# A change to a kernel

A Trainium2 kernel in raw Bass. Each change is traced through the code before it is run; then its result is given, and at the end why.

## The inputs

From the reference program:

~~~python
kernel_name = 'mk_cond_resid_d2_seqx_r4_108ae1'
~~~

The reference program's inputs, by name, type and shape:

~~~text
x: float32 [8, 256, 1024]
condB_coeff: float32 [8]
itok_B_6_15: int32 [8]
mask_Bx4096x4096_ik1: int32 [8, 1024, 1024]
L0_cond_W: float32 [1024, 1024]
L0_cond_b: float32 [1024]
L1_cond_base_weight: float32 [1024, 1024]
L1_cond_base_bias: float32 [1024]
L1_cond_lora_A_w: float32 [32, 16, 1024]
L1_cond_lora_B_w: float32 [32, 1024, 16]
~~~

## The kernel

This version passes the check below. Parts that the changes do not touch are left out, as marked.

~~~python
from contextlib import ExitStack
import concourse.bass as bass
from concourse import mybir
F32 = mybir.dt.float32
F32R = mybir.dt.float32r
I32 = mybir.dt.int32
ALU = mybir.AluOpType
ACT = mybir.ActivationFunctionType
P = 128
Q = 32
HALF = 512
def two_layer_kernel(nc, x, coeff, ids, mask, W0, b0, W1, b1, lora_a, lora_b, out):
    NB, S, D = x.shape
    NL, R, _ = lora_a.shape
    KT = D // P
    TG = HALF // P
    ST = S // P
    NS = NB * KT
    MS = 4
    WS = 3
    W0S = 3
    W1S = 3
    assert (NB, S, D, R) == (8, 256, 1024, 16) and NB * R == P
    Z0, L1B, HB, TB = 0, 4, 6, (5, 7)
# ... lines 25 to 34 left out
    WR = R + D + R
    EDGES = (0, 352, 696, D + R)
    ZB = ((0, 2, 3), (1, 6, 7))
    number = {u[:3]: n for n, u in enumerate(units)}
    def w1_place(c):
        return c if c < 3 else (c - 3) % 2
    def w1_last(c):
        return c - 3 if c < 5 else c - 2
    def copied(u):
        return sum(v[0] == "w0" for v in units[:u + 1])
    def parted(u):
        return sum(v[0] in ("w1", "a", "b") for v in units[:u + 1])
    def x_split(b, g):
        return 4 + 2 * (b - 1) + 2 - g
    def first_split(st, g):
        return 2 * st + g + 1
    def first_lo_split(st, g):
        return 2 * g + st + 1
    def l1_bank(n):
        if n < KT:
            return TB[0] if n == 0 else L1B
        return L1B + n % 2
    def z_cut(b, j):
        g = j if b % 2 == 0 else 2 - j
        lo, hi = EDGES[g], EDGES[g + 1]
        if b % 2 == 0:
            skip = R if j == 0 else 0
            return slice(lo, hi), slice(skip, hi - lo), slice(lo + skip - R, hi - R), slice(0, R)
        end = hi - R if j == 0 else hi
        return slice(R + lo, R + hi), slice(0, end - lo), slice(lo, end), slice(hi - lo - R, hi - lo)
    def sums_before(b):
        return 4 + 6 * (b - 1) if b else 0
    def moves_before(b):
        return 2 + 3 * (b - 1) if b else 0
    def stores_before(b):
        return 2 + 3 * (b - 1) if b else 0
    LAST = ((0, 0), (1, 0), (0, 1), (0, 2), (1, 1), (1, 2))
    HELD = ((1, 1), (1, 2))
    def sum_at(b, t):
        return LAST[t] if b == NB - 1 else divmod(t, 3)
    def h_hi_before(b):
        return 3 + 2 * (b - 1) if b else 0
    with ExitStack() as ctx:
        def sb(name, shape, dt=F32):
            return ctx.enter_context(nc.sbuf_tensor(name, shape, dt))
        def sem(name):
            return ctx.enter_context(nc.semaphore(name))
# ... lines 82 to 84 left out
        whi = sb("whi", [P, WS, KT, P], F32R)
        wlo = sb("wlo", [P, WS, KT, P], F32R)
        wm = sb("wm", [P, MS, D])
        xraw_at = nc.sbuf_base
        xraw = sb("xraw", [P, S // Q, S])
        xrows = nc.alloc_sbuf_tensor_at("xrows", [P, ST, D], F32, offset=xraw_at)
        xt_at = nc.sbuf_base
        xt = sb("xt", [P, TG, S])
        zeros = nc.alloc_sbuf_tensor_at("zeros", [P, HALF], F32R, offset=xt_at)
        xhl_at = nc.sbuf_base
        xhl = sb("xhl", [P, 2, KT, 2 * S], F32R)
        w0raw = nc.alloc_sbuf_tensor_at("w0raw", [P, W0S, D], F32, offset=xhl_at + KT * 2 * S * 4)
        bsort = nc.alloc_sbuf_tensor_at("bsort", [P, KT, P], F32, offset=xhl_at + KT * 2 * S * 4 + W0S * D * 4)
        yhl = sb("yhl", [P, 2, 2 * S], F32R)
        ysum_at = nc.sbuf_base
        ysum = sb("ysum", [P, 2, S])
        b0row = nc.alloc_sbuf_tensor_at("b0row", [KT, P], F32, offset=ysum_at)
        zst_at = nc.sbuf_base
        zst = sb("zst", [P, ST, D])
        w1raw = [nc.alloc_sbuf_tensor_at(f"w1raw{s}", [P, KT, P], F32, offset=zst_at + s * 4096 if s < 2 else xt_at) for s in range(W1S)]
        braw_at = nc.sbuf_base
        braw = sb("braw", [P, D])
        h_rows = nc.alloc_sbuf_tensor_at("h_rows", [Q, ST, P], F32, offset=braw_at)
        bt_at = nc.sbuf_base
        bt = sb("bt", [P, D], F32R)
        araw = nc.alloc_sbuf_tensor_at("araw", [P, D], F32, offset=bt_at)
        ht = sb("ht", [P, S], F32R)
        at = sb("at", [P, KT, 2 * P], F32R)
# ... lines 113 to 117 left out
        ident = sb("ident", [P, P])
        b0col = sb("b0col", [P, KT])
# ... lines 120 to 124 left out
        ps = ctx.enter_context(nc.psum_tensor("ps", [P, 8, HALF], F32))
# ... lines 126 to 146 left out
        b0_turned = sem("b0_turned")
        b0_moved = sem("b0_moved")
# ... lines 149 to 156 left out
        x_hi = sem("x_hi")
        x_lo = sem("x_lo")
        first_made = sem("first_made")
        first_hi = sem("first_hi")
        first_lo = sem("first_lo")
        w_made = sem("w_made")
        w_hi = sem("w_hi")
        w_lo = sem("w_lo")
        l1_done = sem("l1_done")
        y_half = sem("y_half")
        y_made = sem("y_made")
        y_hi = sem("y_hi")
        y_lo = sem("y_lo")
        l2_done = sem("l2_done")
# ... lines 171 to 180 left out
        def part_views(u, part):
            kind, c, h, bank = units[u]
            src = ps[:, bank, :]
            if kind == "w1":
                return (w1hi, w1lo)[part][:, c, R + h * HALF:R + (h + 1) * HALF], src
            if kind == "a":
                dst = at[:, 4 * h:4 * h + 4, :].rearrange("p k (b two r) -> p k b two r", b=NB, two=2)
                return dst[:, :, :, part, :], src.rearrange("p (k b r) -> p k b r", k=4, b=NB)
            dst = bhl[:, part, :].rearrange("p (m o) -> p o m", o=KT)[:, 4 * h:4 * h + 4, :]
            return dst, src.rearrange("p (o m) -> p o m", o=4)
        @block.sync
        def _(sp):
            def load_mask(n):
                b, c = divmod(n, KT)
                s = n % MS
                if n >= MS:
                    sp.wait_ge(w_lo, n - MS + 1)
                src = mask[b].rearrange("(p k) o -> p k o", k=KT)[:, :, c * P:(c + 1) * P]
                dst = wm[:, s, :].bitcast(I32).rearrange("p (k o) -> p k o", k=KT)
                sp.dma_start(dst, src).then_inc(mask_in[s], 16)
            def load_x(b):
                if b == 1:
                    sp.wait_ge(unit_turned, number["x", 1, 1] + 1)
                else:
                    sp.wait_ge(x_turned, 2 * (b - 1))
                for r in range(S // Q):
                    src = x[b, r * Q:(r + 1) * Q, :].rearrange("q (a f) -> a q f", f=S)
                    sp.dma_start(xraw[:, r, :], src).then_inc(x_in, 16)
            def load_rows(st):
                sp.dma_start(xrows[:, st, :], x[0, st * P:(st + 1) * P, :]).then_inc(rows_in[st], 16)
            def load_b0():
                sp.dma_start(b0row[:, :], b0.rearrange("(c p) -> c p", p=P)).then_inc(b0_in, 16)
            def load_b1():
                sp.dma_start(b1raw[:, :], b1.rearrange("(e o) -> e o", e=1)).then_inc(b1_in, 16)
            def load_w0(c):
                s = c % W0S
                if c >= W0S:
                    sp.wait_ge(unit_turned, number["w0", c - W0S, 1] + 1)
                sp.dma_start(w0raw[:, s, :], W0[c * P:(c + 1) * P, :]).then_inc(w0_in[c], 16)
            def load_w1(c):
                if c == 2:
                    sp.wait_ge(unit_turned, number["w0", 1, 0] + 1)
                elif c > 2:
                    sp.wait_ge(unit_turned, number["w1", w1_last(c), 1] + 1)
                src = W1.rearrange("(m p) k -> p m k", p=P)[:, :, c * P:(c + 1) * P]
                sp.dma_start(w1raw[w1_place(c)][:, :, :], src).then_inc(w1_in[c], 16)
            def read_names(adapters):
                return [sp.value_load(id_row[0:1, e:e + 1], min_val=0, max_val=NL - 1) for e in adapters]
            def load_a(adapters):
                for e in adapters:
                    src = lora_a[bass.ds(names[e], 1)].rearrange("e r d -> (e r) d")
                    sp.dma_start(araw[e * R:(e + 1) * R, :], src).then_inc(a_in, 16)
            def load_b(adapters):
                for e in adapters:
                    src = lora_b[bass.ds(names[e], 1)].rearrange("e (p o) r -> (e p) (o r)", p=P)
                    sp.dma_start(braw[:, e * P:(e + 1) * P], src).then_inc(b_in, 16)
            def move_bias():
                sp.wait_ge(consts_set, 3)
                sp.wait_ge(bias_hi, 1)
                sp.dma_start(bt[80:81, :].bitcast(F32), b1hi[:, :].bitcast(F32)).then_inc(bias_moved, 16)
                sp.wait_ge(bias_lo, 1)
                sp.dma_start(bt[81:82, :].bitcast(F32), b1lo[:, :].bitcast(F32)).then_inc(bias_moved, 16)
            def load_bt(b):
                if b == 0:
                    sp.wait_ge(parts_lo, parted(number["b", 0, 1]))
                else:
                    sp.wait_ge(z_done, sums_before(b))
                rows = slice(b * R, (b + 1) * R)
                for r in range(0, 80, R):
                    sp.dma_start(bt[r:r + R, :].bitcast(F32), bhl[rows, 0, :].bitcast(F32)).then_inc(bt_in, 16)
                sp.dma_start(bt[96:96 + R, :].bitcast(F32), bhl[rows, 1, :].bitcast(F32)).then_inc(bt_in, 16)
            def store_z(b, q):
                st = q // 2 if b == 0 else q // 3
                if q % 2 == 0:
                    sp.wait_ge(z_moved_act, moves_before(b) + q // 2 + 1)
                else:
                    sp.wait_ge(z_moved_dve, moves_before(b) + q // 2 + 1)
                cols = slice(q % 2 * HALF, (q % 2 + 1) * HALF) if b == 0 else z_cut(b, q % 3)[2]
                sp.dma_start(out[b, st * P:(st + 1) * P, cols], zst[:, st, cols]).then_inc(z_stored[st], 16)
            def store_last(t):
                st, j = LAST[t]
                if t % 2 == 0 or t == 3:
                    sp.wait_ge(z_moved_act, moves_before(NB - 1) + (1 if t == 0 else 2))
                if t % 2 == 1:
                    sp.wait_ge(z_moved_dve, moves_before(NB - 1) + t // 2 + 1)
                cols = z_cut(NB - 1, j)[2]
                if t == 3:
                    other = z_cut(NB - 1, LAST[2][1])[2]
                    cols = slice(min(cols.start, other.start), max(cols.stop, other.stop))
                sp.dma_start(out[NB - 1, st * P:(st + 1) * P, cols], zst[:, st, cols]).then_inc(z_stored[st], 16)
# ... lines 271 to 326 left out
        def _(pool):
            def eye_w0(c):
                s = c % W0S
                pool.wait_ge(w0_in[c], 16)
                diag = w0raw[:, s, c * P:(c + 1) * P]
                nc.gpsimd.tensor_tensor(diag, diag, ident[:, :], ALU.add).then_inc(w0_eyed, 1)
            def eye_w1(c):
                pool.wait_ge(w1_in[c], 16)
                diag = w1raw[w1_place(c)][:, c, :]
                nc.gpsimd.tensor_tensor(diag, diag, ident[:, :], ALU.add).then_inc(w1_eyed, 1)
            def bias_parts():
                pool.wait_ge(b1_in, 16)
                nc.gpsimd.tensor_copy(b1hi[:, :], b1raw[:, :]).then_inc(bias_hi, 1)
                pool.wait_ge(bias_hi, 1)
                nc.gpsimd.tensor_tensor(b1lo[:, :], b1raw[:, :], b1hi[:, :].bitcast(F32), ALU.subtract).then_inc(bias_lo, 1)
            def clear_bt():
                pool.wait_ge(unit_turned, number["a", 0, 1] + 1)
                nc.gpsimd.memset(bt[:, :].bitcast(F32), 0.0).then_inc(consts_set, 1)
            def sort_b():
                pool.wait_ge(b_in, 16 * NB)
                nc.gpsimd.tensor_copy(bsort[:, :, :].rearrange("p o (b r) -> p o b r", b=NB),
                                      braw[:, :].rearrange("p (b o r) -> p o b r", b=NB, o=KT)).then_inc(b_sorted, 1)
            def place_a(b):
                if b == 1:
                    pool.wait_ge(parts_lo, parted(number["a", 0, 1]))
                elif b >= 3:
                    pool.wait_ge(l2_done, KT * (b - 1))
                slot = 0 if b % 2 == 0 else R + D
                for part, row in enumerate((w1hi, w1lo)):
                    nc.gpsimd.tensor_copy(row[:, :, slot:slot + R],
                                          at[:, :, (2 * b + part) * R:(2 * b + part + 1) * R].bitcast(F32)).then_inc(a_placed, 1)
            nc.gpsimd.memset(zeros[:, :].bitcast(F32), 0.0).then_inc(consts_set, 1)
            nc.gpsimd.memset(ht[:, :].bitcast(F32), 1.0).then_inc(consts_set, 1)
            nc.gpsimd.memset(ident[:, :], 0.0).then_inc(ident_set, 1)
            pool.wait_ge(ident_set, 1)
            nc.gpsimd.affine_select(out=ident[:, :], in_=ident[:, :], compare_op=ALU.not_equal, fill=1.0, base=0,
# ... lines 363 to 390 left out
        def _(act):
            def copy_w0(c, h):
                u = number["w0", c, h]
                act.wait_ge(unit_turned, u + 1)
                nc.scalar.activation(w0t[:, c, 4 * h:4 * h + 4, :],
                                     ps[:, units[u][3], :].rearrange("p (t o) -> p t o", t=TG),
                                     ACT.Copy).then_inc(w0_copied, 1)
            def split_hi(kind, c, h):
                u = number[kind, c, h]
                act.wait_ge(unit_turned, u + 1)
                if kind == "b":
                    act.wait_ge(bias_moved, 32)
                dst, src = part_views(u, 0)
                nc.scalar.activation(dst, src, ACT.Copy).then_inc(parts_hi, 1)
            def chunk_hi(n):
                act.wait_ge(w_made, n + 1)
                if n >= WS:
                    act.wait_ge(l1_done, n - WS + 1)
                b = n // KT
                nc.scalar.activation(whi[:, n % WS, :, :], wm[:, n % MS, :].rearrange("p (k o) -> p k o", k=KT),
                                     ACT.Identity, bias=cs_minus[:, b:b + 1]).then_inc(w_hi, 1)
            def half_chunk_hi(n, g):
                if g == 0:
                    act.wait_ge(first_made, n + 1)
                else:
                    act.wait_ge(w_made, n + 1)
                k = slice(g * TG, (g + 1) * TG)
                op = nc.scalar.activation(whi[:, n, k, :], wm[:, n, g * HALF:(g + 1) * HALF].rearrange("p (k o) -> p k o", k=TG),
                                          ACT.Identity, bias=cs_minus[:, 0:1])
                if g == 0:
                    op.then_inc(first_hi, 1)
                else:
                    op.then_inc(w_hi, 1)
            def rows_hi(b, g):
                act.wait_ge(x_turned, 2 * (b - 1) + 2 - g)
                if b == 1 and g == 1:
                    act.wait_ge(unit_turned, max(number["w0", 5, 1], number["b", 0, 1]) + 1)
                elif b == 1:
                    act.wait_ge(unit_turned, number["w0", KT - 1, 1] + 1)
                if b >= 2:
                    act.wait_ge(l1_done, KT * (b - 1))
                nc.scalar.activation(xhl[:, b % 2, g * TG:(g + 1) * TG, 0:S], xt[:, :, :], ACT.Copy).then_inc(x_hi, 1)
            def first_rows_hi(st, g):
                u = number["x", st, g]
                act.wait_ge(unit_turned, u + 1)
                nc.scalar.activation(xhl[:, 0, g * TG:(g + 1) * TG, st * P:(st + 1) * P],
                                     ps[:, units[u][3], :].rearrange("p (k m) -> p k m", k=TG),
                                     ACT.Copy).then_inc(x_hi, 1)
            def half_y(n):
                act.wait_ge(l1_done, n + 1)
                if n == 0:
                    act.wait_ge(b0_moved, 1)
                if n >= 2:
                    act.wait_ge(y_lo, n - 1)
                nc.scalar.activation(ysum[:, n % 2, :], ps[:, l1_bank(n), S:2 * S], ACT.Identity,
                                     bias=b0col[:, n % KT:n % KT + 1]).then_inc(y_half, 1)
            def y_parts_hi(n):
                act.wait_ge(y_made, n + 1)
                if n >= 2:
                    act.wait_ge(l2_done, n - 1)
                nc.scalar.activation(yhl[:, n % 2, 0:S], ysum[:, n % 2, :], ACT.Copy).then_inc(y_hi, 1)
            def first_h_parts_hi():
                act.wait_ge(h_done, 1)
                act.wait_ge(consts_set, 2)
                nc.scalar.activation(ht[0:2 * R, :], ps[0:2 * R, HB, 0:S], ACT.Copy).then_inc(h_hi, 1)
                nc.scalar.activation(ht[64:64 + R, :], ps[0:R, HB, S:2 * S], ACT.Copy).then_inc(h_hi, 1)
                act.wait_ge(h_hi, 1)
                nc.scalar.activation(ht[96:96 + R, :], ht[0:R, :].bitcast(F32), ACT.Copy).then_inc(h_hi, 1)
            def h_parts_hi(b):
                act.wait_ge(h_turned, b)
                act.wait_ge(h_cleared, 1)
                act.wait_ge(z_done, sums_before(b))
                nc.scalar.activation(ht[0:R, :], h_rows[0:R, :, :].rearrange("r t m -> r (t m)"), ACT.Copy).then_inc(h_hi, 1)
                act.wait_ge(h_hi, h_hi_before(b) + 1)
                nc.scalar.activation(ht[96:96 + R, :], ht[0:R, :].bitcast(F32), ACT.Copy).then_inc(h_hi, 1)
            def first_move_z(st):
                act.wait_ge(z_done, 2 * st + 1)
                nc.scalar.activation(zst[:, st, 0:HALF], ps[:, Z0 + 2 * st, :], ACT.Copy).then_inc(z_moved_act, 1)
            def move_z(b, t):
                st, j = sum_at(b, t)
                act.wait_ge(z_done, sums_before(b) + t + 1)
                act.wait_ge(z_stored[st], 16 * stores_before(b))
                _, cut, cols, _ = z_cut(b, j)
                nc.scalar.activation(zst[:, st, cols], ps[:, ZB[st][j], cut], ACT.Copy).then_inc(z_moved_act, 1)
# ... lines 475 to 480 left out
            first_rows_hi(0, 0)
            half_chunk_hi(0, 1)
            first_rows_hi(0, 1)
            first_rows_hi(1, 0)
            first_rows_hi(1, 1)
            copy_w0(1, 0)
            copy_w0(1, 1)
            half_chunk_hi(1, 0)
            half_chunk_hi(1, 1)
            half_y(0)
            y_parts_hi(0)
            split_hi("w1", 0, 0)
            split_hi("w1", 0, 1)
            for n in range(1, KT):
                if n + 1 < KT:
                    copy_w0(n + 1, 0)
                    copy_w0(n + 1, 1)
                if n == 3:
                    y_parts_hi(2)
                half_y(n)
                if n in (4, 5):
                    split_hi("b", 0, n - 4)
                chunk_hi(n + 1)
                if n != 2:
                    y_parts_hi(n)
                split_hi("w1", n, 0)
                split_hi("w1", n, 1)
                if n == 2:
                    split_hi("a", 0, 0)
                    split_hi("a", 0, 1)
                if n in (5, 6):
                    rows_hi(1, 6 - n)
            for n in range(KT, NS):
                b, c = divmod(n, KT)
# ... lines 515 to 540 left out
        def _(dve):
            def split_lo(kind, c, h):
                u = number[kind, c, h]
                dve.wait_ge(parts_hi, parted(u))
                hi, src = part_views(u, 0)
                lo, _ = part_views(u, 1)
                nc.vector.tensor_tensor(lo, src, hi.bitcast(F32), ALU.subtract).then_inc(parts_lo, 1)
            def turn_rows(b, g):
                dve.wait_ge(x_in, 128 * b)
                dve.wait_ge(x_lo, x_split(b, g) - 1)
                if b == 1:
                    dve.wait_ge(unit_turned, number["w1", 2, 1] + 1)
                nc.vector.transpose(xt[:, :, :].rearrange("p t (n q) -> p n t q", q=Q),
                                    xraw[:, :, :].rearrange("p n (i k) -> p n k i", k=KT)[:, :, g * TG:(g + 1) * TG, :]).then_inc(x_turned, 1)
            def rows_lo(b, g):
                dve.wait_ge(x_hi, x_split(b, g))
                k = slice(g * TG, (g + 1) * TG)
                nc.vector.tensor_tensor(xhl[:, b % 2, k, S:2 * S], xt[:, :, :], xhl[:, b % 2, k, 0:S].bitcast(F32),
                                        ALU.subtract).then_inc(x_lo, 1)
            def first_rows_lo(st, g):
                u = number["x", st, g]
                dve.wait_ge(x_hi, first_split(st, g))
                k = slice(g * TG, (g + 1) * TG)
                nc.vector.tensor_tensor(xhl[:, 0, k, S + st * P:S + (st + 1) * P],
                                        ps[:, units[u][3], :].rearrange("p (k m) -> p k m", k=TG),
                                        xhl[:, 0, k, st * P:(st + 1) * P].bitcast(F32), ALU.subtract).then_inc(x_lo, 1)
            def make_w(n):
                b, c = divmod(n, KT)
                dve.wait_ge(mask_in[n % MS], 16 * (n // MS + 1))
                if b == 0:
                    dve.wait_ge(w0_copied, 2 * (c + 1))
                chunk = wm[:, n % MS, :]
                nc.vector.scalar_tensor_tensor(chunk, chunk.bitcast(I32), cs_twice[:, b:b + 1], w0t[:, c, :, :].rearrange("p k o -> p (k o)"),
                                               ALU.mult, ALU.add).then_inc(w_made, 1)
            def chunk_lo(n):
                dve.wait_ge(w_hi, n + 1)
                s = n % WS
                b = n // KT
                nc.vector.scalar_tensor_tensor(wlo[:, s, :, :], wm[:, n % MS, :].rearrange("p (k o) -> p k o", k=KT),
                                               cs_minus[:, b:b + 1], whi[:, s, :, :].bitcast(F32),
                                               ALU.add, ALU.subtract).then_inc(w_lo, 1)
            def half_make_w(n, g):
                dve.wait_ge(mask_in[n], 16)
                dve.wait_ge(w0_copied, 2 * n + g + 1)
                half = wm[:, n, g * HALF:(g + 1) * HALF]
                op = nc.vector.scalar_tensor_tensor(half, half.bitcast(I32), cs_twice[:, 0:1],
                                                    w0t[:, n, g * TG:(g + 1) * TG, :].rearrange("p k o -> p (k o)"), ALU.mult, ALU.add)
                if g == 0:
                    op.then_inc(first_made, 1)
                else:
                    op.then_inc(w_made, 1)
            def half_chunk_lo(n, g):
                if g == 0:
                    dve.wait_ge(first_hi, n + 1)
                else:
                    dve.wait_ge(w_hi, n + 1)
                k = slice(g * TG, (g + 1) * TG)
                op = nc.vector.scalar_tensor_tensor(wlo[:, n, k, :], wm[:, n, g * HALF:(g + 1) * HALF].rearrange("p (k o) -> p k o", k=TG),
                                                    cs_minus[:, 0:1], whi[:, n, k, :].bitcast(F32), ALU.add, ALU.subtract)
                if g == 0:
                    op.then_inc(first_lo, 1)
                else:
                    op.then_inc(w_lo, 1)
            def move_b0():
                dve.wait_ge(b0_turned, 1)
                nc.vector.tensor_copy(b0col[:, :], ps[:, L1B, 0:KT]).then_inc(b0_moved, 1)
            def make_y(n):
                dve.wait_ge(y_half, n + 1)
                row = ysum[:, n % 2, :]
                nc.vector.tensor_tensor(row, ps[:, l1_bank(n), 0:S], row, ALU.add).then_inc(y_made, 1)
            def y_parts_lo(n):
                dve.wait_ge(y_hi, n + 1)
                nc.vector.tensor_tensor(yhl[:, n % 2, S:2 * S], ysum[:, n % 2, :], yhl[:, n % 2, 0:S].bitcast(F32),
                                        ALU.subtract).then_inc(y_lo, 1)
            def first_h_parts_lo():
                dve.wait_ge(h_hi, 2)
                nc.vector.tensor_tensor(ht[32:32 + 2 * R, :], ps[0:2 * R, HB, 0:S], ht[0:2 * R, :].bitcast(F32),
                                        ALU.subtract).then_inc(h_lo, 1)
            def turn_h(b):
                dve.wait_ge(h_done, b + 1)
                if b >= 2:
                    dve.wait_ge(h_hi, h_hi_before(b))
                first = z_cut(b, 0)[3].start
                for a in range(P // Q):
                    op = nc.vector.transpose(h_rows[:, :, a * Q:(a + 1) * Q],
                                             ps[a * Q:(a + 1) * Q, ZB[0][0]:ZB[1][0] + 1, first:first + Q])
                op.then_inc(h_turned, 1)
            def h_parts_lo(b):
                dve.wait_ge(h_hi, h_hi_before(b) + 1)
                nc.vector.tensor_tensor(ht[32:32 + R, :], h_rows[0:R, :, :].rearrange("r t m -> r (t m)"), ht[0:R, :].bitcast(F32),
                                        ALU.subtract).then_inc(h_lo, 1)
            def first_move_z(st):
                dve.wait_ge(z_done, 2 * st + 2)
                nc.vector.tensor_copy(zst[:, st, HALF:], ps[:, Z0 + 2 * st + 1, :]).then_inc(z_moved_dve, 1)
            def move_z(b, t):
                st, j = sum_at(b, t)
                dve.wait_ge(z_done, sums_before(b) + t + 1)
                dve.wait_ge(z_stored[st], 16 * stores_before(b))
                _, cut, cols, _ = z_cut(b, j)
                nc.vector.tensor_copy(zst[:, st, cols], ps[:, ZB[st][j], cut]).then_inc(z_moved_dve, 1)
            dve.wait_ge(coeff_in, 16)
            dve.wait_ge(consts_set, 2)
            nc.vector.tensor_scalar(cs_rows[:, :], ht[0:NB, 0:P].bitcast(F32), cs_col[:, 0:1], None, ALU.mult).then_inc(coeff_spread, 1)
            dve.wait_ge(coeff_turned, 1)
            nc.vector.tensor_scalar(cs_twice[:, :], ps[:, L1B, 0:NB], 2.0, None, ALU.mult).then_inc(coeff_made, 1)
            nc.vector.tensor_scalar(cs_minus[:, :], ps[:, L1B, 0:NB], -1.0, None, ALU.mult).then_inc(coeff_made, 1)
            dve.wait_ge(coeff_made, 2)
            half_make_w(0, 0)
            half_make_w(0, 1)
            half_chunk_lo(0, 0)
            first_rows_lo(0, 0)
            half_chunk_lo(0, 1)
            first_rows_lo(1, 0)
            first_rows_lo(0, 1)
            first_rows_lo(1, 1)
            half_make_w(1, 0)
            half_make_w(1, 1)
            half_chunk_lo(1, 0)
            half_chunk_lo(1, 1)
            move_b0()
            make_y(0)
            y_parts_lo(0)
            split_lo("w1", 0, 0)
            split_lo("w1", 0, 1)
            for n in range(1, KT):
                make_w(n + 1)
                if n == 3:
                    y_parts_lo(2)
                if n == KT - 1:
                    rows_lo(1, 0)
                make_y(n)
                if n in (4, 5):
                    split_lo("b", 0, n - 4)
                chunk_lo(n + 1)
                if n != 2:
                    y_parts_lo(n)
                split_lo("w1", n, 0)
                if n == KT - 1:
                    make_w(KT + 1)
                split_lo("w1", n, 1)
                if n == 2:
                    split_lo("a", 0, 0)
                    split_lo("a", 0, 1)
                if n == 5:
                    rows_lo(1, 1)
# ... lines 686 to 713 left out
            h_parts_lo(NB - 1)
            for q in (1, 3, 5):
                move_z(NB - 1, q)
        @block.tensor
        def _(pe):
            def turn_unit(kind, c, h):
                u = number[kind, c, h]
                bank = units[u][3]
                before = [v for v in range(u) if units[v][3] == bank]
                if u == number["w0", 2, 0]:
                    pe.wait_ge(y_made, 1)
                if before and units[before[-1]][0] == "x":
                    pe.wait_ge(x_lo, first_lo_split(*units[before[-1]][1:3]))
                elif before and units[before[-1]][0] == "w0":
                    pe.wait_ge(w0_copied, copied(before[-1]))
                elif before:
                    pe.wait_ge(parts_lo, parted(before[-1]))
                if kind == "w0":
                    pe.wait_ge(w0_eyed, c + 1)
                    raw = w0raw[:, c % W0S, :].rearrange("p (j k) -> p k j", k=KT)
                    cut = [raw[:, 4 * h + m, :] for m in range(4)]
                elif kind == "w1":
                    pe.wait_ge(w1_eyed, c + 1)
                    cut = [w1raw[w1_place(c)][:, 4 * h + m, :] for m in range(4)]
                elif kind == "x":
                    pe.wait_ge(rows_in[c], 16)
                    raw = xrows[:, c, :].rearrange("p (j k) -> p k j", k=KT)
                    cut = [raw[:, 4 * h + m, :] for m in range(4)]
                elif kind == "a":
                    pe.wait_ge(a_in, 16 * NB)
                    cut = [araw[:, (4 * h + m) * P:(4 * h + m + 1) * P] for m in range(4)]
                else:
                    pe.wait_ge(b_sorted, 1)
                    cut = [bsort[:, 4 * h + m, :] for m in range(4)]
                for m in range(4):
                    op = nc.tensor.transpose(ps[:, bank, m * P:(m + 1) * P], cut[m], ident[:, :])
                op.then_inc(unit_turned, 1)
            def layer1(n, ks):
                b, c = divmod(n, KT)
                bank = l1_bank(n)
                s = n % WS
                if ks[0] == 0:
                    if n < 2:
                        pe.wait_ge(first_lo, n + 1)
                    else:
                        pe.wait_ge(w_lo, n + 1)
                    if n == 1:
                        pe.wait_ge(b0_moved, 1)
                    elif 0 < n <= KT:
                        pe.wait_ge(y_made, n)
                    elif n > KT:
                        pe.wait_ge(y_made, n - 1)
                    if n == KT + 1:
                        pe.wait_ge(parts_lo, parted(number["w1", KT - 1, 0]))
                    if c == 0 and b > 0:
                        pe.wait_ge(x_lo, x_split(b, 0))
                for k in ks:
                    if n < 2 and k == TG:
                        pe.wait_ge(w_lo, n + 1)
                    if n == 0 and k % TG == 0:
                        pe.wait_ge(x_lo, first_lo_split(ST - 1, k // TG))
                    nc.tensor.matmul(ps[:, bank, :], whi[:, s, k, :], xhl[:, b % 2, k, :],
                                     start=(k == 0), stop=False, skip_group_check=True)
                    op = nc.tensor.matmul(ps[:, bank, 0:S], wlo[:, s, k, :], xhl[:, b % 2, k, 0:S],
                                          start=False, stop=(k == KT - 1), skip_group_check=True)
                if ks[-1] == KT - 1:
                    op.then_inc(l1_done, 1)
            def first_layer1(ks, low):
                if ks[0] == 0 and not low:
                    pe.wait_ge(first_lo, 1)
                for k in ks:
                    if k == TG and not low:
                        pe.wait_ge(w_lo, 1)
                    if k % TG == 0 and low:
                        pe.wait_ge(x_lo, first_lo_split(ST - 1, k // TG))
                    elif k % TG == 0:
                        pe.wait_ge(x_hi, first_split(ST - 1, k // TG))
                    if low:
                        op = nc.tensor.matmul(ps[:, l1_bank(0), S:], whi[:, 0, k, :], xhl[:, 0, k, S:],
                                              start=(k == 0), stop=(k == KT - 1), skip_group_check=True)
                    else:
                        nc.tensor.matmul(ps[:, l1_bank(0), 0:S], whi[:, 0, k, :], xhl[:, 0, k, 0:S],
                                         start=(k == 0), stop=False, skip_group_check=True)
                        nc.tensor.matmul(ps[:, l1_bank(0), 0:S], wlo[:, 0, k, :], xhl[:, 0, k, 0:S],
                                         start=False, stop=(k == KT - 1), skip_group_check=True)
                if low and ks[-1] == KT - 1:
                    op.then_inc(l1_done, 1)
            def adapter_h(n):
                b, c = divmod(n, KT)
                if n == 0:
                    pe.wait_ge(parts_lo, parted(number["a", 0, 1]))
                pe.wait_ge(y_lo, n + 1)
                op = nc.tensor.matmul(ps[:, HB, :], at[:, c, b * 2 * R:b * 2 * R + P], yhl[:, n % 2, :],
                                      start=(c == 0), stop=(c == KT - 1))
                if n < 2:
                    op.then_inc(l2_done, 1)
                if c == KT - 1:
                    op.then_inc(h_done, 1)
            def first_layer2(c, st, oh):
                j = 2 * st + oh
                if j == 0:
                    pe.wait_ge(parts_lo, parted(number["w1", c, 1]))
                    pe.wait_ge(y_lo, c + 1)
                hi = yhl[:, c % 2, st * P:(st + 1) * P]
                lo = yhl[:, c % 2, S + st * P:S + (st + 1) * P]
                cols = slice(R + oh * HALF, R + (oh + 1) * HALF)
                nc.tensor.matmul(ps[:, Z0 + j, :], hi, w1hi[:, c, cols], start=(c == 0), stop=False)
                nc.tensor.matmul(ps[:, Z0 + j, :], hi, w1lo[:, c, cols], start=False, stop=False)
                op = nc.tensor.matmul(ps[:, Z0 + j, :], lo, w1hi[:, c, cols], start=False, stop=False)
                if j == 3 and c > 1:
                    op.then_inc(l2_done, 1)
            def layer2(n, st, j):
                b, c = divmod(n, KT)
                q = 3 * st + j
                if c == 0 and q == 0:
# ... lines 829 to 843 left out
                if q == 5:
                    op.then_inc(l2_done, 1)
                if c == KT - 1 and q == 3:
                    op.then_inc(h_done, 1)
            def first_finish(st, oh):
                if st == 0 and oh == 0:
                    pe.wait_ge(h_hi, 3)
                    pe.wait_ge(h_lo, 1)
                    pe.wait_ge(bt_in, 96)
                    pe.wait_ge(bias_moved, 32)
                nc.tensor.matmul(ps[:, Z0 + 2 * st + oh, :], ht[:, st * P:(st + 1) * P],
                                 bt[:, oh * HALF:(oh + 1) * HALF], start=False, stop=True).then_inc(z_done, 1)
            def finish(b, st, j):
                if st == 0 and j == 0:
                    pe.wait_ge(h_hi, h_hi_before(b + 1))
                    pe.wait_ge(h_lo, b + 1)
                    pe.wait_ge(bt_in, 96 * (b + 1))
                _, cut, cols, _ = z_cut(b, j)
                nc.tensor.matmul(ps[:, ZB[st][j], cut], ht[:, st * P:(st + 1) * P], bt[:, cols],
                                 start=False, stop=True, skip_group_check=True).then_inc(z_done, 1)
            def turn_b0():
                pe.wait_ge(b0_in, 16)
                pe.wait_ge(coeff_made, 2)
                nc.tensor.transpose(ps[:, L1B, 0:KT], b0row[:, :], ident[0:KT, 0:KT]).then_inc(b0_turned, 1)
            def idle_products(count):
                for _ in range(count):
                    nc.tensor.matmul(ps[:, TB[0], :], zeros[:, 0:P], zeros[:, :], start=True, stop=True)
            pe.wait_ge(consts_set, 1)
            idle_products(5)
            pe.wait_ge(ident_set, 2)
            turn_unit("w0", 0, 0)
            turn_unit("w0", 0, 1)
            pe.wait_ge(coeff_spread, 1)
            nc.tensor.transpose(ps[:, L1B, 0:NB], cs_rows[:, :], ident[0:NB, 0:NB]).then_inc(coeff_turned, 1)
            idle_products(2)
            turn_unit("x", 0, 0)
            turn_unit("x", 0, 1)
            turn_unit("x", 1, 0)
            turn_unit("x", 1, 1)
            turn_b0()
            idle_products(3)
            turn_unit("w0", 1, 0)
            turn_unit("w0", 1, 1)
            first_layer1(range(0, 4), False)
            first_layer1(range(4, 8), False)
            first_layer1(range(0, 4), True)
            first_layer1(range(4, 8), True)
            for n in range(1, KT + 1):
                if n == 1:
                    layer1(n, range(0, 2))
                    turn_unit("w1", 0, 0)
                    turn_unit("w1", 0, 1)
                    layer1(n, range(2, 4))
                    turn_unit("w0", n + 1, 0)
                    layer1(n, range(4, 6))
                    turn_unit("w0", n + 1, 1)
                    layer1(n, range(6, 8))
                elif n + 1 < KT:
                    layer1(n, range(0, 2))
                    turn_unit("w0", n + 1, 0)
                    layer1(n, range(2, 4))
                    turn_unit("w0", n + 1, 1)
                    if n == 3:
                        adapter_h(0)
                        adapter_h(1)
                    layer1(n, range(4, 6))
                    layer1(n, range(6, 8))
                else:
                    for k in range(0, KT, 2):
                        layer1(n, range(k, k + 2))
                m = n - 1
                if n in (4, 5):
                    turn_unit("b", 0, n - 4)
                if m >= 2:
                    adapter_h(m)
                first_layer2(m, 0, 0)
                if n < KT:
                    turn_unit("w1", n, 0)
                first_layer2(m, 0, 1)
# ... lines 923 to 935 left out
            for n in range(KT + 1, NS):
                b, c = divmod(n, KT)
                m = n - 1
                if c == 0:
                    layer1(n, range(0, 4))
                    pe.wait_ge(y_lo, m + 1)
                    layer2(m, 0, 0)
                    layer2(m, 1, 0)
# ... lines 944 to 951 left out
                else:
                    layer1(n, range(0, 8))
                    pe.wait_ge(y_lo, m + 1)
                    for st in range(ST):
                        for j in range(3):
                            if n < NS - 1 or (st, j) not in HELD:
                                layer2(m, st, j)
            pe.wait_ge(y_lo, NS)
            layer2(NS - 1, 0, 0)
            layer2(NS - 1, 1, 0)
# ... lines 962 to 970 left out
_INS = ["x", "condB_coeff", "itok_B_6_15", "mask_Bx4096x4096_ik1", "L0_cond_W", "L0_cond_b",
        "L1_cond_base_weight", "L1_cond_base_bias", "L1_cond_lora_A_w", "L1_cond_lora_B_w"]
_OUTS = [((8, 256, 1024), "float32")]
def kernel(**inputs):
# ... lines 975 to 980 left out
    for name in _INS:
        a = _np.ascontiguousarray(inputs[name])
        arrays[f"in_{name}_dram"] = a
        args.append(nc.dram_tensor(f"in_{name}_dram", a.shape, _mybir.dt.from_np(a.dtype), kind="ExternalInput").ap())
    for i, (shape, dtype) in enumerate(_OUTS):
        dt = _mybir.dt.from_np(_np.dtype(dtype))
        args.append(nc.dram_tensor(f"out_{i}_dram", shape, dt, kind="ExternalOutput").ap())
# ... lines 988 to 992 left out
~~~

## The check

Each version is built for the chip and then run in the instruction-level simulator with its race detector on. The run must end, and the outputs must be finite and agree with the reference within bounds. A version can fail by a data race, a semaphore race, a deadlock, NaN or inf, wrong values, a read of memory that it has not written, or a refusal by the build. The simulator fills memory that was never written with NaN and refuses most reads of bytes that still belong to an earlier tile.

## Change 1, to the kernel above

~~~diff
--- before.py
+++ after.py
@@ -50,9 +50,9 @@
         return 2 * st + g + 1
     def first_lo_split(st, g):
         return 2 * g + st + 1
+    def first_sums(n):
+        return slice(n % 2 * S, n % 2 * S + S)
     def l1_bank(n):
-        if n < KT:
-            return TB[0] if n == 0 else L1B
         return L1B + n % 2
     def z_cut(b, j):
         g = j if b % 2 == 0 else 2 - j
@@ -436,18 +436,23 @@
                 nc.scalar.activation(xhl[:, 0, g * TG:(g + 1) * TG, st * P:(st + 1) * P],
                                      ps[:, units[u][3], :].rearrange("p (k m) -> p k m", k=TG),
                                      ACT.Copy).then_inc(x_hi, 1)
-            def half_y(n):
+            def first_y_hi(n):
                 act.wait_ge(l1_done, n + 1)
                 if n == 0:
                     act.wait_ge(b0_moved, 1)
+                if n >= 2:
+                    act.wait_ge(l2_done, n - 1)
+                nc.scalar.activation(yhl[:, n % 2, 0:S], ps[:, L1B, first_sums(n)], ACT.Identity,
+                                     bias=b0col[:, n:n + 1]).then_inc(y_hi, 1)
+            def half_y(n):
+                act.wait_ge(l1_done, n + 1)
                 if n >= 2:
                     act.wait_ge(y_lo, n - 1)
                 nc.scalar.activation(ysum[:, n % 2, :], ps[:, l1_bank(n), S:2 * S], ACT.Identity,
                                      bias=b0col[:, n % KT:n % KT + 1]).then_inc(y_half, 1)
             def y_parts_hi(n):
-                act.wait_ge(y_made, n + 1)
-                if n >= 2:
-                    act.wait_ge(l2_done, n - 1)
+                act.wait_ge(y_made, n - KT + 1)
+                act.wait_ge(l2_done, n - 1)
                 nc.scalar.activation(yhl[:, n % 2, 0:S], ysum[:, n % 2, :], ACT.Copy).then_inc(y_hi, 1)
             def first_h_parts_hi():
                 act.wait_ge(h_done, 1)
@@ -487,8 +492,7 @@
             copy_w0(1, 1)
             half_chunk_hi(1, 0)
             half_chunk_hi(1, 1)
-            half_y(0)
-            y_parts_hi(0)
+            first_y_hi(0)
             split_hi("w1", 0, 0)
             split_hi("w1", 0, 1)
             for n in range(1, KT):
@@ -496,13 +500,12 @@
                     copy_w0(n + 1, 0)
                     copy_w0(n + 1, 1)
                 if n == 3:
-                    y_parts_hi(2)
-                half_y(n)
+                    first_y_hi(2)
                 if n in (4, 5):
                     split_hi("b", 0, n - 4)
                 chunk_hi(n + 1)
                 if n != 2:
-                    y_parts_hi(n)
+                    first_y_hi(n)
                 split_hi("w1", n, 0)
                 split_hi("w1", n, 1)
                 if n == 2:
@@ -603,9 +606,13 @@
                     op.then_inc(w_lo, 1)
             def move_b0():
                 dve.wait_ge(b0_turned, 1)
-                nc.vector.tensor_copy(b0col[:, :], ps[:, L1B, 0:KT]).then_inc(b0_moved, 1)
+                nc.vector.tensor_copy(b0col[:, :], ps[:, L1B, S:S + KT]).then_inc(b0_moved, 1)
+            def first_y_lo(n):
+                dve.wait_ge(y_hi, n + 1)
+                nc.vector.scalar_tensor_tensor(yhl[:, n % 2, S:2 * S], ps[:, L1B, first_sums(n)], b0col[:, n:n + 1],
+                                               yhl[:, n % 2, 0:S].bitcast(F32), ALU.add, ALU.subtract).then_inc(y_lo, 1)
             def make_y(n):
-                dve.wait_ge(y_half, n + 1)
+                dve.wait_ge(y_half, n - KT + 1)
                 row = ysum[:, n % 2, :]
                 nc.vector.tensor_tensor(row, ps[:, l1_bank(n), 0:S], row, ALU.add).then_inc(y_made, 1)
             def y_parts_lo(n):
@@ -658,22 +665,20 @@
             half_chunk_lo(1, 0)
             half_chunk_lo(1, 1)
             move_b0()
-            make_y(0)
-            y_parts_lo(0)
+            first_y_lo(0)
             split_lo("w1", 0, 0)
             split_lo("w1", 0, 1)
             for n in range(1, KT):
                 make_w(n + 1)
                 if n == 3:
-                    y_parts_lo(2)
+                    first_y_lo(2)
                 if n == KT - 1:
                     rows_lo(1, 0)
-                make_y(n)
                 if n in (4, 5):
                     split_lo("b", 0, n - 4)
                 chunk_lo(n + 1)
                 if n != 2:
-                    y_parts_lo(n)
+                    first_y_lo(n)
                 split_lo("w1", n, 0)
                 if n == KT - 1:
                     make_w(KT + 1)
@@ -720,8 +725,6 @@
                 u = number[kind, c, h]
                 bank = units[u][3]
                 before = [v for v in range(u) if units[v][3] == bank]
-                if u == number["w0", 2, 0]:
-                    pe.wait_ge(y_made, 1)
                 if before and units[before[-1]][0] == "x":
                     pe.wait_ge(x_lo, first_lo_split(*units[before[-1]][1:3]))
                 elif before and units[before[-1]][0] == "w0":
@@ -748,55 +751,55 @@
                 for m in range(4):
                     op = nc.tensor.transpose(ps[:, bank, m * P:(m + 1) * P], cut[m], ident[:, :])
                 op.then_inc(unit_turned, 1)
-            def layer1(n, ks):
-                b, c = divmod(n, KT)
-                bank = l1_bank(n)
-                s = n % WS
-                if ks[0] == 0:
+            def first_layer1(n, ks, low=None):
+                s, sums = n % WS, first_sums(n)
+                if ks[0] == 0 and not low:
                     if n < 2:
                         pe.wait_ge(first_lo, n + 1)
                     else:
                         pe.wait_ge(w_lo, n + 1)
                     if n == 1:
                         pe.wait_ge(b0_moved, 1)
-                    elif 0 < n <= KT:
-                        pe.wait_ge(y_made, n)
-                    elif n > KT:
-                        pe.wait_ge(y_made, n - 1)
-                    if n == KT + 1:
+                    elif n > 1:
+                        pe.wait_ge(y_lo, n - 1)
+                for k in ks:
+                    if n < 2 and k == TG and not low:
+                        pe.wait_ge(w_lo, n + 1)
+                    if n == 0 and k % TG == 0 and low:
+                        pe.wait_ge(x_lo, first_lo_split(ST - 1, k // TG))
+                    elif n == 0 and k % TG == 0:
+                        pe.wait_ge(x_hi, first_split(ST - 1, k // TG))
+                    if not low:
+                        nc.tensor.matmul(ps[:, L1B, sums], whi[:, s, k, :], xhl[:, 0, k, 0:S],
+                                         start=(k == 0), stop=False, skip_group_check=True)
+                    if low is not False:
+                        op = nc.tensor.matmul(ps[:, L1B, sums], whi[:, s, k, :], xhl[:, 0, k, S:],
+                                              start=False, stop=(low is True and k == KT - 1), skip_group_check=True)
+                    if not low:
+                        op = nc.tensor.matmul(ps[:, L1B, sums], wlo[:, s, k, :], xhl[:, 0, k, 0:S],
+                                              start=False, stop=(low is None and k == KT - 1), skip_group_check=True)
+                if ks[-1] == KT - 1 and low is not False:
+                    op.then_inc(l1_done, 1)
+            def layer1(n, ks):
+                b, c = divmod(n, KT)
+                bank = l1_bank(n)
+                s = n % WS
+                if ks[0] == 0:
+                    pe.wait_ge(w_lo, n + 1)
+                    if n == KT:
+                        pe.wait_ge(y_lo, KT)
+                    elif n == KT + 1:
                         pe.wait_ge(parts_lo, parted(number["w1", KT - 1, 0]))
-                    if c == 0 and b > 0:
+                    else:
+                        pe.wait_ge(y_made, n - 1 - KT)
+                    if c == 0:
                         pe.wait_ge(x_lo, x_split(b, 0))
                 for k in ks:
-                    if n < 2 and k == TG:
-                        pe.wait_ge(w_lo, n + 1)
-                    if n == 0 and k % TG == 0:
-                        pe.wait_ge(x_lo, first_lo_split(ST - 1, k // TG))
                     nc.tensor.matmul(ps[:, bank, :], whi[:, s, k, :], xhl[:, b % 2, k, :],
                                      start=(k == 0), stop=False, skip_group_check=True)
                     op = nc.tensor.matmul(ps[:, bank, 0:S], wlo[:, s, k, :], xhl[:, b % 2, k, 0:S],
                                           start=False, stop=(k == KT - 1), skip_group_check=True)
                 if ks[-1] == KT - 1:
-                    op.then_inc(l1_done, 1)
-            def first_layer1(ks, low):
-                if ks[0] == 0 and not low:
-                    pe.wait_ge(first_lo, 1)
-                for k in ks:
-                    if k == TG and not low:
-                        pe.wait_ge(w_lo, 1)
-                    if k % TG == 0 and low:
-                        pe.wait_ge(x_lo, first_lo_split(ST - 1, k // TG))
-                    elif k % TG == 0:
-                        pe.wait_ge(x_hi, first_split(ST - 1, k // TG))
-                    if low:
-                        op = nc.tensor.matmul(ps[:, l1_bank(0), S:], whi[:, 0, k, :], xhl[:, 0, k, S:],
-                                              start=(k == 0), stop=(k == KT - 1), skip_group_check=True)
-                    else:
-                        nc.tensor.matmul(ps[:, l1_bank(0), 0:S], whi[:, 0, k, :], xhl[:, 0, k, 0:S],
-                                         start=(k == 0), stop=False, skip_group_check=True)
-                        nc.tensor.matmul(ps[:, l1_bank(0), 0:S], wlo[:, 0, k, :], xhl[:, 0, k, 0:S],
-                                         start=False, stop=(k == KT - 1), skip_group_check=True)
-                if low and ks[-1] == KT - 1:
                     op.then_inc(l1_done, 1)
             def adapter_h(n):
                 b, c = divmod(n, KT)
@@ -864,7 +867,7 @@
             def turn_b0():
                 pe.wait_ge(b0_in, 16)
                 pe.wait_ge(coeff_made, 2)
-                nc.tensor.transpose(ps[:, L1B, 0:KT], b0row[:, :], ident[0:KT, 0:KT]).then_inc(b0_turned, 1)
+                nc.tensor.transpose(ps[:, L1B, S:S + KT], b0row[:, :], ident[0:KT, 0:KT]).then_inc(b0_turned, 1)
             def idle_products(count):
                 for _ in range(count):
                     nc.tensor.matmul(ps[:, TB[0], :], zeros[:, 0:P], zeros[:, :], start=True, stop=True)
@@ -884,33 +887,36 @@
             idle_products(3)
             turn_unit("w0", 1, 0)
             turn_unit("w0", 1, 1)
-            first_layer1(range(0, 4), False)
-            first_layer1(range(4, 8), False)
-            first_layer1(range(0, 4), True)
-            first_layer1(range(4, 8), True)
+            first_layer1(0, range(0, 4), False)
+            first_layer1(0, range(4, 8), False)
+            first_layer1(0, range(0, 4), True)
+            first_layer1(0, range(4, 8), True)
             for n in range(1, KT + 1):
                 if n == 1:
-                    layer1(n, range(0, 2))
+                    first_layer1(n, range(0, 2))
                     turn_unit("w1", 0, 0)
                     turn_unit("w1", 0, 1)
-                    layer1(n, range(2, 4))
+                    first_layer1(n, range(2, 4))
                     turn_unit("w0", n + 1, 0)
-                    layer1(n, range(4, 6))
+                    first_layer1(n, range(4, 6))
                     turn_unit("w0", n + 1, 1)
-                    layer1(n, range(6, 8))
+                    first_layer1(n, range(6, 8))
                 elif n + 1 < KT:
-                    layer1(n, range(0, 2))
+                    first_layer1(n, range(0, 2))
                     turn_unit("w0", n + 1, 0)
-                    layer1(n, range(2, 4))
+                    first_layer1(n, range(2, 4))
                     turn_unit("w0", n + 1, 1)
                     if n == 3:
                         adapter_h(0)
                         adapter_h(1)
-                    layer1(n, range(4, 6))
-                    layer1(n, range(6, 8))
+                    first_layer1(n, range(4, 6))
+                    first_layer1(n, range(6, 8))
                 else:
                     for k in range(0, KT, 2):
-                        layer1(n, range(k, k + 2))
+                        if n < KT:
+                            first_layer1(n, range(k, k + 2))
+                        else:
+                            layer1(n, range(k, k + 2))
                 m = n - 1
                 if n in (4, 5):
                     turn_unit("b", 0, n - 4)
~~~

### Trace

1. Hunks in order.
   - `first_sums(n)` is new: columns 0:256 for even n, 256:512 for odd n. `l1_bank` loses its n < KT branch.
   - ACT: `first_y_hi` is new. It reads `ps[:, L1B, first_sums(n)]` and `b0col`, writes `yhl` hi and increments `y_hi`. `half_y` and `y_parts_hi` now serve n >= 8, with `y_made` counted from KT.
   - ACT calls: the eight batch-0 trips use `first_y_hi`.
   - DVE: `move_b0` reads columns 256:264 of L1B. `first_y_lo` is new. `make_y` waits `n - KT + 1`.
   - DVE calls: `first_y_lo` replaces `make_y` and `y_parts_lo` for n < 8.
   - PE: `turn_unit` loses its `y_made` wait. `first_layer1` covers n = 0..7 in bank 4. `layer1` covers n >= 8. `turn_b0` writes columns 256:264.
   - PE calls: the main loop chooses between the two.

2. Semaphore counts. `y_half` and `y_made` were formerly incremented in every trip, and are now incremented from n = 8 on. `make_y(8)` waits `y_half` 1 and `y_parts_hi(8)` waits `y_made` 1. PE `layer1(10)` waits `y_made` 1, so chunk 8's sums in bank 4 have been consumed before they are rewritten. `layer1(8)` waits `y_lo` 8, which covers all batch-0 reads of bank 4. `layer1(9)` goes to bank 5 and waits on the last parts there. `y_hi` and `y_lo` still rise once per n, so `half_y(8)` with `y_lo` >= 7 is consistent. The printed counts agree. Some later trips are left out.

3. Could batch 0 deadlock? At n = 1 PE waits `first_lo` 2 and `b0_moved` 1. DVE reaches `move_b0` after `half_chunk_lo(1, 1)`, which needs only w0 unit 1 and the mask. At n = 3 ACT's `first_y_hi(2)` waits `l2_done` 1. PE issues `adapter_h(0)` within trip 3, after `turn_unit("w0", 4, 1)`. Before that PE needs `y_lo` 2, `w_lo` 4 and w0 copies. ACT runs `copy_w0(4, 0)` and `copy_w0(4, 1)` ahead of `first_y_hi(2)`, and both `first_y_lo(1)` and `chunk_lo(3)` stand earlier in their queues. At n = 7 PE needs `y_lo` 6 and `w_lo` 8; chunk 7 is split in trip 6. No cycle appears.

4. Operands of `first_y_lo`: in0 is in PSUM, the scalar is `b0col`, in1 is `yhl` in SBUF. That is one PSUM tensor, and the Trainium skill's PSUM page permits at most one for a VectorE instruction. The value is (sum + b0) - hi, the low part. `b0col` is written by `move_b0`; `first_y_hi(0)` waits `b0_moved`, and `first_y_lo(0)` waits `y_hi` 1. Nothing is read before it is written.

5. Accumulation. For n = 0 the `low=False` calls do `start` at k = 0 and the `low=True` calls add with `start=False` into the same 256 columns. For n = 1..7 each k issues hi·hi, hi·lo, lo·hi, with one start at k = 0. Does the start for n = 1 damage n = 0? The skill's PSUM page says that `first_mm` clears the bits of the whole 2 KiB bank but not its data. MATMULs complete in program order, so group 0 has ended by then. The old sums survive, as do the b0 columns when group 0 starts. The values are sound.

6. `yhl` reuse: `first_y_hi(n)` waits `l2_done` n - 1 for n >= 2, so the layer-2 reads of slot n % 2 are over. `first_y_lo` follows through `y_hi`. Closed.

7. The removed wait in `turn_unit`, `pe.wait_ge(y_made, 1)`, protected TB[0] while chunk 0's sums lay in bank 5. Chunk 0 is now in bank 4, so that reason has gone. The remaining waits name the previous unit of each bank. The `units` table is left out, so its bank numbers are not checked here.

8. Next, the bank itself. Does anything keep PE out of bank 4 while another engine reads it? Take n = 1. PE waits `first_lo` 2 and `b0_moved` 1, then writes `ps[:, 4, 256:512]`. Meanwhile `first_y_hi(0)` on ACT, released by `l1_done` 1 and `b0_moved` 1, reads `ps[:, 4, 0:256]`, and `first_y_lo(0)` on DVE reads the same. PE does not wait on `y_hi` 1 or `y_lo` 1 before these writes; the matmuls for n = 1 do not depend on those reads. The columns are disjoint, but the bank and all four quadrants are shared.

9. Middle trip, n = 4: PE waits `y_lo` >= 3, meaning that chunk 2 has been read out. Chunk 3's sums are in columns 256:512, and `first_y_hi(3)` and `first_y_lo(3)` need only `l1_done` 4 on the PE side. PE writes columns 0:256 of bank 4 with no wait on `y_lo` 4. Last trip, n = 7: PE waits `y_lo` 6 while chunk 6 may still be read. The pattern holds in every trip from 1 on. The earlier code waited `y_made` n before writing bank 4 again, which kept the readers apart from the writer.

10. A second, earlier pair: `turn_b0` leaves b0 in columns 256:264 of bank 4, and `move_b0` reads them late in DVE's queue, after `half_chunk_lo(1, 1)`. `first_layer1(0, ...)` writes columns 0:256 of bank 4 and waits on `first_lo`, `x_hi`, `w_lo` and `x_lo`, never on `b0_moved`; that wait applies only for n == 1. Formerly chunk 0 used TB[0], a different bank. So PE's writes for n = 0 and DVE's read are unordered too.

11. Do disjoint columns excuse it? The PSUM page states that a TensorE write together with a VectorE or ScalarE access in one bank × quadrant raises `PSUM_COLLISION`, measured also for disjoint columns, and that guarding must be by bank × quadrant. Column separation therefore orders nothing, and no semaphore in steps 8 to 10 supplies the order.

12. Weighing: counts, progress, operands and arithmetic hold in the printed lines. The fault is bank 4, shared without order between PE writes and ACT or DVE reads, first at `move_b0` against chunk 0 and then in each trip n = 1..7. The forecast is a data race of the PSUM bank kind. The remaining doubt is whether the detector compares banks or only bytes, since bytewise the accesses are disjoint.

Verdict before the run: it fails with a data race (chance of passing: 22 in 100).

### Result

The version failed with a data race.

~~~text
PsumBankConflict: PSUM bank conflict (core 0): DVE READ(ps) and the earlier PE WRITE(ps) both use PSUM bank 4, partitions 0-31, and nothing orders them: the earlier instruction is PE instruction #68 and engine DVE is only synchronized with PE instructions through #44.
Prior Instruction I-2286 :  PE Matmult out=[dt.float32@ps_set+2048:[[4096, 128], [1, 256]]] in=[dt.float32r@xhl_set+3840:[[8192, 128], [1, 256]], dt.float32r@whi_set+896:[[3072, 128], [1, 128]]] start_tensor_calc=False stop_tensor_calc=True tile_size=(128, 128) tile_position=(0, 0)  update:S[l1_done]++1
Current Instruction I-1465 : DVE TensorCopy wait:S[b0_turned]>=1 out=[dt.float32@b0col_set:[[8, 128], [1, 8]]] in=[dt.float32@ps_set+2304:[[4096, 128], [1, 8]]]  update:S[b0_moved]++1
~~~

## Trying a fix

Step 10 found it: DVE's `TensorCopy` at 2304 is `move_b0`; PE #68 is chunk 0's k = 7 low product at 2048, `l1_done`'s increment. Steps 8 and 9 found the later pairs. Chunk 0 needs `b0_moved` 1; chunk n needs `y_lo` n.

~~~diff
--- before.py
+++ after.py
@@ -759,8 +759,8 @@
                     else:
                         pe.wait_ge(w_lo, n + 1)
-                    if n == 1:
+                    if n == 0:
                         pe.wait_ge(b0_moved, 1)
-                    elif n > 1:
-                        pe.wait_ge(y_lo, n - 1)
+                    else:
+                        pe.wait_ge(y_lo, n)
                 for k in ks:
                     if n < 2 and k == TG and not low:
@@ -903,11 +903,14 @@
                     first_layer1(n, range(6, 8))
                 elif n + 1 < KT:
-                    first_layer1(n, range(0, 2))
+                    if n != 3:
+                        first_layer1(n, range(0, 2))
                     turn_unit("w0", n + 1, 0)
-                    first_layer1(n, range(2, 4))
+                    if n != 3:
+                        first_layer1(n, range(2, 4))
                     turn_unit("w0", n + 1, 1)
                     if n == 3:
                         adapter_h(0)
                         adapter_h(1)
+                        first_layer1(n, range(0, 4))
                     first_layer1(n, range(4, 6))
                     first_layer1(n, range(6, 8))
~~~

Both readers of bank 4 finish before PE rewrites it, since `first_y_lo` follows `first_y_hi`. The new risk is deadlock at n = 3: `y_lo` 3 needs `copy_w0(4, ...)`, `make_w(4)` and `l2_done` 1, so the w0 turns and `adapter_h(0)` now precede chunk 3. Elsewhere `first_y_lo(n - 1)` directly follows `chunk_lo(n)`, already awaited through `w_lo`. Left-out lines and a fault hidden behind the first remain the doubt. Chance of passing: 85 in 100.

The patched version passed the check.

The pass confirms the `PsumBankConflict` gone and, with the reordered trip 3, no deadlock; neither hunk was run alone, and the patched version was not run on a chip. It cures the fault, giving up PE's filling of one half while the other is read. "Directly follows" fails for chunk 1: `move_b0` intervenes, and `w_lo` 2 is awaited only at k = 4. Chunk 0 now waits for chunk 1's splits too, because `move_b0` stands behind them in DVE's queue; moving `move_b0` earlier would lift that (not run).

## Why change 1 failed

By the skill's PSUM page, engines are kept apart per bank and quadrant, whatever the columns. Before the change chunk 0 lay in bank 5, chunk 1 entered bank 4 behind `b0_moved`, and chunks 2 to 8 waited for `y_made` n. By the same page a chip is harmed wherever the accesses overlap in time: `PSUM_COLLISION` and mostly wrong reads, disjoint columns included (not run).

The trace in hindsight. The forecast was right. Step 10 decided it, and step 11 supplies the rule. Two asides say "only" too broadly, without effect on the verdict. In step 3, `half_chunk_lo(1, 1)` itself waits `w_hi` 2, and the x splits stand before it in DVE's queue. In step 9, `first_y_hi(3)` also waits `l2_done` 2, which PE's order puts before `l1_done` 4.

The result settles step 12's doubt: the checker compares banks, since columns 0:256 and 256:264 are disjoint.

The second fault, in steps 8 and 9, is real by the printed waits, though the message does not show it. Chunk n waited only for `y_lo` n - 1, and the `w_lo` wait does not cover the later read by `first_y_lo(n - 1)`. The patched version has `pe.wait_ge(y_lo, n)` before chunks 1 to 7.

Step 3's finding of no cycle holds, in the printed lines, for the waits as changed. It does not carry over to the stronger wait: in the old order of trip 3, `y_lo` 3 would have hung on `adapter_h(0)` and on w0 turns queued behind it.

Step 7 left the bank numbers in `units` unchecked because they are left out.

To carry over. When a change moves accumulations into another PSUM bank or splits a bank by columns, list every other engine's read or write of that bank in the same 32-partition quadrants, one-off setup copies included, and find the wait that orders each against the new writes. Before adding such a wait, check that nothing it depends on is queued behind it.
